# Gated cross-attention, two routed expert layers and slot attention

A Trainium2 kernel in raw Bass, and a series of changes to it. Each change is traced through the code, then its result is given.

The kernel runs one program per engine, and the engines meet only through counted semaphores. Cross-attention walks a list of active query tiles and key blocks whose length is computed on chip: the tensor engine makes scores in `ps` banks 0 and 1, the scalar engine exponentiates them, and the vector engine keeps a running maximum, sum and accumulator. A second loop over `tiles` projects the results, one `ps` bank per tile, and the vector engine multiplies them by the mask `keep` and adds them to `xT`. A routed expert layer, slot attention with a gated recurrent update and a second routed expert layer follow, each behind a layer norm `ln(k)`. Chains of vector steps count up one semaphore through `step`, which waits for the running count unless `wait=False` is given.

## The inputs

The reference program's inputs, by name, type and shape:

~~~text
x: float32 [16, 56, 128]
ctx_1024: float32 [16, 1500, 128]
mask_BxS2_bk0: bool [16, 1500]
mask_BxS_bk0: bool [16, 56]
g_xattn: float32 [2]
g_ffn: float32 [2]
L0_xattn_Wq: float32 [128, 1024]
L0_xattn_Wkv: float32 [128, 2048]
L0_xattn_Wout: float32 [1024, 128]
L0_xattn_bout: float32 [128]
L0_ffn_input_ids: int32 [2, 64]
L0_ffn_gate_w: float32 [16, 128]
L0_ffn_gate_b: float32 [16]
L0_ffn_w13: float32 [16, 128, 128]
L0_ffn_w2: float32 [16, 128, 64]
L0_ffn_w13_s: float32 [128, 128]
L0_ffn_w2_s: float32 [128, 64]
L1_xattn_Wq: float32 [128, 128]
L1_xattn_Wk: float32 [128, 128]
L1_xattn_Wv: float32 [128, 128]
L1_xattn_gru_wih: float32 [384, 128]
L1_xattn_gru_whh: float32 [384, 128]
L1_xattn_gru_bih: float32 [384]
L1_xattn_gru_bhh: float32 [384]
L1_xattn_slot_norm_w: float32 [128]
L1_xattn_input_norm_w: float32 [128]
L1_ffn_gate_w: float32 [128, 32]
L1_ffn_gate_b: float32 [32]
L1_ffn_w1: float32 [32, 128, 512]
L1_ffn_b1: float32 [32, 512]
L1_ffn_w2: float32 [32, 512, 128]
L1_ffn_b2: float32 [32, 128]
~~~

## The kernel

This version passes the check below. Parts that the changes do not touch are left out, as marked.

~~~python
from contextlib import ExitStack
import concourse.bass as bass
from concourse import mybir
F32 = mybir.dt.float32
BF16 = mybir.dt.bfloat16
I32 = mybir.dt.int32
U32 = mybir.dt.uint32
U8 = mybir.dt.uint8
ALU = mybir.AluOpType
ACT = mybir.ActivationFunctionType
AX = mybir.AxisListType
B, S, D, M = 16, 56, 128, 1500
T = B * S
HALF = T // 2
NT = T // 128
H, DH = 16, 64
QT = 128 // H
TILES = S // QT
BT = B * TILES
KB, KN = 4, M // 4
KP, KC = 125, 3
ITEMS = BT * KB
BIG = 1e30
NOTHING = BT
UNUSED = BT + 1
KEY_BUFS = 4
AHEAD = 2
E0, F0, TOP0, ROUTE = 16, 64, 4, 2.5
PAIRS = E0 // 2
PARTS = 96
CP, CC = 125, 12
GB = 8
GROUPS = B // GB
QB = GB // 2
QS = QB * S
ITERS = 3
HB = 2 * QB
CH = CC // 2
LOOK = 3
PHASES = 2 * ITERS
KW = 129
WIDE = 96
E1, F1, TOP1, CAP = 32, 512, 2, 68
FC = F1 // 128
SLOTS = E1 * CAP
ST = SLOTS // 128
YC = (ST + 3) // 4
TRASH = SLOTS
EARLY = 8
def build_program(nc, t):
    with ExitStack() as ctx:
        def sb(name, shape, dt=F32):
            return ctx.enter_context(nc.sbuf_tensor(name, shape, dt))
        def sem(name):
            return ctx.enter_context(nc.semaphore(name))
# ... lines 56 to 74 left out
        G = folded[:, 0:H * 128].rearrange("p (h j) -> p h j", h=H)
        MO = folded[:, H * 128:].rearrange("p (h j) -> p h j", h=H)
        MS = sb("MS", [128, 128])
# ... lines 78 to 156 left out
        def carve(n, where="region"):
            tile = {"region": region, "work": work, "early": early, "early_rest": early_rest}[where]
            used[where] += n
            assert used[where] <= tile.shape[1]
            return tile[:, used[where] - n:used[where]]
# ... lines 162 to 184 left out
        P = [carve(KN, "work") for _ in range(2)]
        PT = carve(KC * 128, "work").rearrange("p (c r) -> p c r", c=KC)
# ... lines 187 to 202 left out
        A = [carve(CC * S, "work").rearrange("p (c s) -> p c s", c=CC) for _ in range(2)]
# ... lines 204 to 221 left out
        ps = ctx.enter_context(nc.psum_tensor("ps", [128, 8, 512], F32))
# ... lines 223 to 347 left out
        xe_ev = sem("xe_ev")
        h_mm = sem("h_mm")
        h_b = sem("h_b")
        h_ok = sem("h_ok")
        ye_mm = sem("ye_mm")
        ye_ok = sem("ye_ok")
        yt_mm = sem("yt_mm")
        yt_ev = sem("yt_ev")
        out_s = sem("out_s")
        xe_dram = t["xe_scratch"]
        ys_dram = t["ys_scratch"]
        block = ctx.enter_context(nc.Block())
        def half(h):
            return slice(h * HALF, (h + 1) * HALF)
        def bcast(ap, n):
            return ap.unsqueeze(len(ap.shape)).to_broadcast([*ap.shape, n])
        def by_tile(ap):
            return ap.rearrange("p (b t q) -> p t b q", t=TILES, q=QT)
        def over_tiles(ap):
            return ap.unsqueeze(1).to_broadcast([ap.shape[0], NT, ap.shape[1]])
        def phases(eng, phase):
            for g in range(GROUPS):
                phase(g, 0, g * PHASES)
                with eng.Fori(0, ITERS - 1) as it:
                    for w in (1, 2):
                        phase(g, w, eng.snap(it * 2 + (g * PHASES + w)))
                phase(g, PHASES - 1, g * PHASES + PHASES - 1)
        def quad(g, k):
            return slice((g * 2 + k) * QS, (g * 2 + k + 1) * QS)
        def slot_rows_after(c):
            return (min((c + 1) * 512, SLOTS) - 1) // (4 * CAP) * 4 + 3
        def expert_rows_after(c):
            return 4 * c - 6
        def loads_next(g, w):
            return w == 0 or (w == PHASES - 1 and g + 1 < GROUPS)
        def prepares(g, w):
            return w < PHASES - 1 or g + 1 < GROUPS
        @block.sync
        def _(sp):
            sp.dma_start(xT[:, :], t["xT"]).then_inc(ld_x, 16)
            ctx_b = t["ctx"].rearrange("b (p c) d -> b p (c d)", p=CP)
            def load_batch(dst, b, done):
                for p0, p1 in ((0, 112), (112, CP)):
                    sp.dma_start(dst[p0:p1, :], ctx_b[bass.ds(b, 1), p0:p1, :].rearrange("a p c -> (a p) c")).then_inc(done, 16)
            load_batch(mctx[0], 0, ld_mctx[0])
            for dst, name in ((wqT, "wqT"), (wkT, "wkT")):
# ... lines 394 to 419 left out
            def load_item(j, k):
                blk = sp.value_load(item_blk[0:1, bass.ds(j, 1)], min_val=0, max_val=B * KB - 1)
                sp.wait_ge(s_mm, j + 1)
                sp.dma_start(ictxT[k], t["ctxT_blk"][bass.ds(blk, 1), :, :].rearrange("a p c -> (a p) c")).then_inc(ld_itemT[k], 16)
                sp.dma_start(mask_row[k][0:1, 0:KN], t["kv_blk"][bass.ds(blk, 1), :]).then_inc(ld_itemT[k], 16)
            with sp.Fori(0, (n + 1) // 2) as i:
                for k in range(2):
# ... lines 427 to 429 left out
            sp.wait_ge(ld_item[0], (n + 1) // 2 * 16 + 16)
            sp.wait_ge(x_new, 2)
            for g in range(GROUPS):
                for s in range(GB):
# ... lines 434 to 443 left out
            for part, (j0, j1) in enumerate(((0, 8), (8, ST))):
                sp.dma_start(xe[:, j0:j1, :], xe_dram[j0 * 128:j1 * 128, :].rearrange("(n p) d -> p n d", p=128)).then_inc(ld_xe[part], 16)
            for c in range(YC):
                sp.wait_ge(yt_ev, c + 1)
# ... lines 448 to 454 left out
        def _(gp):
# ... lines 456 to 467 left out
            gp.affine_select(out=bstep[:, :], in_=ones[:BT, 0:TILES - 1], compare_op=ALU.is_ge, fill=0.0,
                             base=-B, pattern=[[-B, TILES - 1]], channel_multiplier=1).then_inc(const, 1)
            gp.affine_select(out=key_sel[:, :, :], in_=key_sel[:, :, :], compare_op=ALU.not_equal, fill=1.0 / M,
                             base=0, pattern=[[1, B], [-1, B]], channel_multiplier=0).then_inc(const, 1)
            gp.iota(iota_e[:, :], pattern=[[1, E1]], base=0, channel_multiplier=0,
                    allow_small_or_imprecise_dtypes=True).then_inc(const, 1)
# ... lines 474 to 488 left out
            gp.memset(zero, 0.0).then_inc(const, 1)
            gp.memset(tilesT[:, :, T:T + 2 * QT], 0.0).then_inc(const, 1)
            gp.wait_ge(const, CONSTS - 1)
            gp.tensor_copy(before_b[:, :], before[:, :]).then_inc(const, 1)
# ... lines 493 to 510 left out
            def item_queries(j, k, loads):
                bt = gp.value_load(item_bt[0:1, bass.ds(j, 1)], min_val=0, max_val=BT)
                gp.wait_ge(ld_itemT[k], loads)
                gp.wait_ge(s_mm, j + 1)
                gp.tensor_copy(Qk[k].rearrange("p (h q) -> p h q", h=H), tilesT[:, :, bass.ds(bt * QT, QT)])
                gp.tensor_scalar(mask_b[k][0:1, 0:KN], mask_row[k][0:1, 0:KN], -1.0, BIG, ALU.add, ALU.mult).then_inc(q_tile, 1)
# ... lines 517 to 529 left out
            gp.wait_ge(pair_ok, 6)
            gp.wait_ge(x_new, 2)
            gp.memset(qT_all, 0.0).then_inc(q_pad, 1)
            gp.wait_ge(rk_sd, 1)
            def key_rms(g):
                for s in range(GB):
                    if g:
                        gp.wait_ge(u_mm, (g * PHASES - 2) * HB + 2 * s + 2)
                    gp.tensor_copy(keys[:, s, :, 128:KW], rms[:, g * GB + s, :].unsqueeze(2)).then_inc(key_col, 1)
            def slot_squares(u, k):
                gp.wait_ge(sl_ok, u + 1)
                gp.tensor_tensor(sq1, slots_x[:, k, :], slots_x[:, k, :], ALU.mult).then_inc(q_sq, 1)
            key_rms(0)
            gp.wait_ge(x_new, 4)
            gp.dma_start(early_w[:, :, :], t["w12"][:, 0:EARLY, :]).then_inc(ld_early, 16)
            slot_squares(0, 0)
            def phase(g, w, u):
                if prepares(g, w):
                    slot_squares(u + 1, 1 - w % 2)
                if w == PHASES - 1 and g + 1 < GROUPS:
                    key_rms(g + 1)
# ... lines 551 to 568 left out
            def ln(k):
                for h in range(2):
                    act.wait_ge(ln_cent, 2 * k + h + 1)
                    act.activation(sq[:, half(h)], cen[:, half(h)], ACT.Square).then_inc(ln_sq, 1)
                act.wait_ge(ln_var, k + 1)
                act.activation(ln_s[:, :], ps[:, 2, 0:NT], ACT.Sqrt, bias=eps_ln[:, :]).then_inc(ln_sd, 1)
# ... lines 575 to 577 left out
            def squares(i, k, b):
                act.wait_ge(ld_mctx[k], i * 32 + 32)
                act.wait_ge(key_ss, b + 1)
                act.activation(msq[k % 2][:CP, :], mctx[k][:CP, :], ACT.Square).then_inc(key_sq, 1)
# ... lines 582 to 588 left out
            def head_queries(b):
                for h in range(2):
                    act.wait_ge(qa_mm, b * 2 + (h + 1))
                    act.copy(tilesT[:, bass.ds(b, 1), half(h)], ps[:, h, 0:HALF].unsqueeze(1)).then_inc(qa_ev, 1)
# ... lines 593 to 602 left out
            def probabilities(j, k):
                act.wait_ge(m_neg, j + 1)
                act.activation(rescale[:, bass.ds(j, 1)], m_before[:, k:k + 1], ACT.Exp, bias=m_minus[:, k:k + 1])
                act.activation(P[k], ps[:, k, 0:KN], ACT.Exp, bias=m_minus[:, k:k + 1],
                               accum_out=l_block[:, bass.ds(j, 1)]).then_inc(p_exp, 1)
            def keep_result(j):
                dst = act.value_load(item_dst[0:1, bass.ds(j, 1)], min_val=0, max_val=UNUSED)
                act.wait_ge(ot_mm, j + 1)
                act.copy(tilesT[:, :, bass.ds(dst * QT, QT)], ps[:, 4, 0:128].rearrange("p (h q) -> p h q", h=H)).then_inc(ot_ev, 1)
            def load_rows(j, k):
                blk = act.value_load(item_blk[0:1, bass.ds(j, 1)], min_val=0, max_val=B * KB - 1)
                act.dma_start(ictx[k][:KP, :, :], t["ctx_blk"][bass.ds(blk, 1), :, :].rearrange("a (p c) d -> (a p) c d", c=KC)).then_inc(ld_item[k], 16)
# ... lines 615 to 654 left out
            def gates_of(v):
                act.wait_ge(gate_mm, v + 1)
                act.activation(rt, ps[:, 0, 0:QS], ACT.Tanh, bias=hb[:, 0:1], scale=0.5).then_inc(gru_t, 1)
                act.activation(zt, ps[:, 0, QS:2 * QS], ACT.Tanh, bias=hb[:, 1:2], scale=0.5).then_inc(gru_t, 1)
            def candidate_of(v):
                act.wait_ge(gru_v, v * 2 + 2)
                act.activation(nt, tmp, ACT.Tanh, bias=bih[:, 2:3]).then_inc(gru_n, 1)
            def slot_rms(u):
                act.wait_ge(q_var, u + 1)
                act.activation(rstd1, ps[:, 0, 0:QS], ACT.Sqrt, bias=eps_rms[:, :]).then_inc(q_sd, 1)
# ... lines 665 to 691 left out
            def expert_rows(c):
                w = min(512, SLOTS - 512 * c)
                act.wait_ge(xe_mm, c + 1)
                act.copy(xeT[:, 512 * c:512 * c + w], ps[:, 4 + c % 2, 0:w]).then_inc(xe_ev, 1)
            expert_rows(0)
            expert_rows(1)
            def slot_rows(c):
                j0, j1 = 4 * c, min(4 * c + 4, ST)
                act.wait_ge(yt_mm, c + 1)
                act.copy(ysr[:, j0:j1, :].rearrange("p n d -> p (n d)"), ps[:, 6 + c % 2, 0:(j1 - j0) * 128]).then_inc(yt_ev, 1)
# ... lines 702 to 716 left out
        def _(v):
            def ln(k):
                for h in range(2):
                    v.wait_ge(ln_mean, 2 * k + h + 1)
                    v.tensor_tensor(cen[:, half(h)], xT[:, half(h)], ps[:, h, 0:HALF], ALU.subtract).then_inc(ln_cent, 1)
                v.wait_ge(ln_sd, k + 1)
                v.reciprocal(ln_s[:, :], ln_s[:, :]).then_inc(ln_rec, 1)
                v.wait_ge(ln_rec, k + 1)
                diag = rstd.rearrange("p (n d) -> p n d", n=NT)
                for j0, j1 in ((0, 4), (4, NT)):
                    v.tensor_tensor(diag[:, j0:j1, :], ident[:, :].unsqueeze(1).to_broadcast([128, j1 - j0, 128]),
                                    bcast(ln_s[:, j0:j1], 128), ALU.mult).then_inc(ln_diag, 1)
                for h in range(2):
                    v.wait_ge(ln_bc, 2 * k + h + 1)
                    v.tensor_tensor(xln[:, half(h)], cen[:, half(h)], ps[:, h, 0:HALF], ALU.mult).then_inc(ln_out, 1)
            def chain(signal):
                count = [0]
                def step(ins, wait=True):
                    count[0] += 1
                    ins.then_inc(signal, 1)
                    if wait:
                        v.wait_ge(signal, count[0])
                step.count = count
                return step
# ... lines 741 to 750 left out
            def key_squares(b, k):
                v.wait_ge(key_sq, b + 1)
                v.tensor_reduce(sumsq[:, bass.ds(b, 1), :], msq[k][:CP, :].rearrange("p (a c d) -> p a c d", a=1, d=D),
                                AX.X, ALU.add).then_inc(key_ss, 1)
            for b in range(2):
                key_squares(b, b % 2)
            step = chain(plan)
            v.wait_ge(ld_mask, 16 * (TILES + 1))
            step(v.tensor_copy(keepq[:, :], qm8[:, :]))
            step(v.tensor_reduce(act_q[:, :], keepq[:, :], AX.X, ALU.max))
# ... lines 761 to 778 left out
            for b in range(KB):
                step(v.tensor_scalar(lists_w[:, b, 1:2], btidx[:, :], float(KB), float(b), ALU.mult, ALU.add), wait=False)
                step(v.tensor_scalar(lists_w[:, b, 3:4], bidx[:, :], -1.0, float(TILES), ALU.mult, ALU.add), wait=False)
                step(v.tensor_copy(first_w[:, b, :], firstc[:, b:b + 1].to_broadcast([BT, 128])), wait=False)
            step(v.scalar_tensor_tensor(btidx[:, :], btidx[:, :], float(TILES), bidx[:, :], ALU.mult, ALU.add))
            for b in range(KB):
                step(v.tensor_scalar(lists_w[:, b, 0:1], btidx[:, :], -float(NOTHING), None, ALU.add), wait=False)
                step(v.tensor_scalar(lists_w[:, b, 2:3], btidx[:, :], -float(UNUSED), lastc[:, b:b + 1], ALU.add, ALU.mult))
            assert step.count[0] == PLAN_LISTS
# ... lines 788 to 790 left out
            for b in range(KB):
                v.tensor_scalar(hot_r[b][:BT, :], iota_r[:BT, :], rank[:, b:b + 1], active[:, b:b + 1],
                                ALU.is_equal, ALU.mult).then_inc(plan_hot, 1)
            key_squares(5, 1)
            v.tensor_tensor(keep_d[:BT, :].rearrange("p (b t q) -> p t b q", t=TILES, q=QT),
                            bcast(ident[:BT, 0:BT].rearrange("p (t b) -> p t b", t=TILES), QT),
                            keepq[:, :].unsqueeze(1).unsqueeze(1).to_broadcast([BT, TILES, B, QT]), ALU.mult).then_inc(plan_hot, 1)
            key_squares(6, 0)
            v.wait_ge(fold_ev, 8)
            v.tensor_reduce(MS[:, :], MO.rearrange("p h j -> p j h"), AX.X, ALU.add).then_inc(fold_sum, 1)
            for b in (7, 8):
                key_squares(b, b % 2)
# ... lines 803 to 807 left out
            step(v.tensor_scalar(first_neg[:, 0:ITEMS], ps[:, 6, 0:ITEMS], -BIG, None, ALU.mult))
            v.tensor_scalar(item_n[:, :], ps[0:1, 2, 1:3], 1.0, None, ALU.max).then_inc(items_ok, 1)
            key_squares(9, 1)
            with v.Fori(5, B // 2) as i:
# ... lines 812 to 815 left out
            def block_maximum(j, k):
                v.wait_ge(s_mm, j + 3)
                v.scalar_tensor_tensor(m_before[:, k:k + 1], m_run[:, :], not_first[:, bass.ds(j, 1)],
                                       first_neg[:, bass.ds(j, 1)], ALU.mult, ALU.add).then_inc(m_prev, 1)
                v.tensor_reduce(m_block[:, k:k + 1], ps[:, k, 0:KN], AX.X, ALU.max).then_inc(s_max, 1)
                v.wait_ge(m_prev, j + 1)
                v.wait_ge(s_max, j + 1)
                v.tensor_tensor(m_run[:, :], m_block[:, k:k + 1], m_before[:, k:k + 1], ALU.max).then_inc(m_new, 1)
                v.wait_ge(m_new, j + 1)
                v.tensor_scalar(m_minus[:, k:k + 1], m_run[:, :], -1.0, None, ALU.mult).then_inc(m_neg, 1)
            def accumulate(j):
                v.wait_ge(p_exp, j + 1)
                v.scalar_tensor_tensor(l_run[:, :], l_run[:, :], rescale[:, bass.ds(j, 1)], l_block[:, bass.ds(j, 1)],
                                       ALU.mult, ALU.add).then_inc(l_ok, 1)
                v.wait_ge(l_ok, j + 1)
                v.reciprocal(l_inv[:, :], l_run[:, :]).then_inc(rl_ok, 1)
                v.wait_ge(o_mm, j + 3)
                v.scalar_tensor_tensor(acc, acc, rescale[:, bass.ds(j, 1)], ps[:, 3, 0:128],
                                       ALU.mult, ALU.add).then_inc(acc_ok, 1)
                v.wait_ge(acc_ok, j + 1)
                v.wait_ge(rl_ok, j + 1)
                v.tensor_scalar(On, acc, l_inv[:, :], None, ALU.mult).then_inc(on_ok, 1)
            v.wait_ge(ld_small, 16 * SMALL)
            v.tensor_scalar(hb[:, :], bih[:, :], 0.5, None, ALU.mult).then_inc(hb_ok, 1)
            v.wait_ge(hb_ok, 1)
            v.scalar_tensor_tensor(hb[:, :], bhh[:, :], 0.5, hb[:, :], ALU.mult, ALU.add).then_inc(hb_ok, 1)
            v.tensor_scalar(wkey_s[:, :], wkey[:, :], float(D) ** -0.5, None, ALU.mult).then_inc(hb_ok, 1)
            keep, base, part = cen, sq, rstd
            v.wait_ge(gates_ok, 1)
            v.wait_ge(keep_mm, 1)
            step = chain(y_keep)
            step(v.tensor_tensor(gate_bout[:, :], bout[:, :], gates[:, 0:1], ALU.mult), wait=False)
            for h in range(2):
                step(v.tensor_scalar(keep[:, half(h)], ps[:, 5 + h, 0:HALF], gates[:, 0:1], None, ALU.mult), wait=(h == 1))
            step(v.tensor_scalar(base, keep, -1.0, gates[:, 0:1], ALU.mult, ALU.add), wait=False)
            n = v.value_load(item_n[0:1, 0:1], min_val=1, max_val=ITEMS)
            tiles = v.value_load(item_n[0:1, 1:2], min_val=1, max_val=TILES)
            for k in range(AHEAD):
                block_maximum(k, k)
            with v.Fori(0, (n + 1) // 2) as i:
                for k in range(2):
                    j = v.snap(i * 2 + k)
                    block_maximum(j + AHEAD, k)
                    accumulate(j)
            v.wait_ge(mean_mm, 1)
            v.tensor_copy(meanT[:, :], ps[:, 7, 0:B]).then_inc(mean_ev, 1)
            base3 = base.rearrange("p (b s) -> p b s", b=B)
            v.wait_ge(ymean_mm, 1)
            step(v.tensor_copy(ymean[:, :], ps[:, 7, 0:B]))
            step(v.tensor_tensor(base3, base3, bcast(ymean[:, :], S), ALU.mult))
            step(v.scalar_tensor_tensor(xT[:, :], base, gate_bout[:, :], xT[:, :], ALU.add, ALU.add))
            assert step.count[0] == Y_KEEP + 3
            with v.Fori(0, tiles) as i:
                tile = bass.ds(TILES - 1 - i, 1)
                y = ps[:, bass.ds(i, 1), 0:B * QT].rearrange("p t (b q) -> p t b q", b=B)
                v.wait_ge(y_mm, i + 1)
                v.tensor_tensor(by_tile(part)[:, tile, :, :], y, by_tile(keep)[:, tile, :, :], ALU.mult).then_inc(y_keep, 1)
                v.wait_ge(y_keep, i * 2 + (Y_KEEP + 4))
                v.tensor_tensor(by_tile(xT[:, :])[:, tile, :, :], by_tile(xT[:, :])[:, tile, :, :],
                                by_tile(part)[:, tile, :, :], ALU.add).then_inc(y_keep, 1)
            v.wait_ge(y_keep, tiles * 2 + (Y_KEEP + 3))
            v.sem_inc(x_new, 2)
            ln(1)
            step = chain(rt0)
            v.wait_ge(sc0_ok, 1)
            step(v.tensor_tensor(bi0[:, :, :], sc0[:, :, :], over_tiles(gb0[:, :]), ALU.add))
            for j in range(NT):
                step(v.max(top8[:, j, :], bi0[:, j, :]), wait=j == NT - 1)
            for j in range(NT):
                step(v.max_index(idx8[:, j, :], top8[:, j, :], bi0[:, j, :]), wait=j == NT - 1)
            step(v.tensor_copy(idxf[:, :, :], idx8[:, :, :]))
            step(v.tensor_tensor(msk[:, :, :], over_tiles(iota_e[:, 0:E0]), bcast(idxf[:, :, 0], E0), ALU.is_equal))
            for k in range(1, TOP0):
                step(v.tensor_tensor(hot[:, :, :], over_tiles(iota_e[:, 0:E0]), bcast(idxf[:, :, k], E0), ALU.is_equal))
                step(v.tensor_tensor(msk[:, :, :], msk[:, :, :], hot[:, :, :], ALU.add))
            step(v.tensor_tensor(msk[:, :, :], msk[:, :, :], sc0[:, :, :], ALU.mult))
            step(v.tensor_reduce(den[:, :], msk[:, :, :], AX.X, ALU.add))
            step(v.reciprocal(den[:, :], den[:, :]))
            step(v.tensor_scalar(den[:, :], den[:, :], ROUTE, None, ALU.mult))
            step(v.tensor_tensor(msk[:, :, :], msk[:, :, :], bcast(den[:, :], E0), ALU.mult))
            v.wait_ge(pair_ok, 6)
            for r in range(0, PARTS, 32):
                step(v.tensor_copy(parts[:, :, r:r + E0], msk[:, :, :]))
                if r + 32 < PARTS:
                    step(v.tensor_tensor(msk[:, :, :], msk[:, :, :], parts[:, :, r:r + E0], ALU.subtract))
            v.sem_inc(comb_ok, 1)
            v.wait_ge(rk_sd, 1)
            v.reciprocal(rkey[:, :, :], rms[:, :, :]).then_inc(rk_ok, 1)
            v.wait_ge(combT_mm, 1)
            for h in range(2):
                v.tensor_copy(combT[:PARTS, half(h)], ps[:PARTS, 6 + h, 0:HALF]).then_inc(combT_ok, 1)
            for j in range(2 * (PAIRS + 1)):
                p = 128 if j // 2 < PAIRS else F0
                v.wait_ge(e0_act, j + 1)
                if j >= 2:
                    v.wait_ge(e0_y, j - 1)
                v.tensor_tensor(hh[j % 2][:p, :], sg[j % 2][:p, :], ps[:p, 2 * (j % 2) + 1, 0:HALF], ALU.mult).then_inc(e0_up, 1)
                v.wait_ge(e0_up, j + 1)
                if j // 2 < PAIRS:
                    v.wait_ge(e0_share, j + 1)
                    v.tensor_tensor(hh[j % 2], hh[j % 2], ps[:, 6 + j % 2, 0:HALF], ALU.mult).then_inc(e0_h, 1)
            v.wait_ge(e0_y, 2 * (PAIRS + 1))
            for h in range(2):
                v.scalar_tensor_tensor(xT[:, half(h)], ps[:, 4 + h, 0:HALF], gates[:, 2:3], xT[:, half(h)],
                                       ALU.mult, ALU.add).then_inc(x_new, 1)
            v.wait_ge(x_new, 4)
            ln(2)
            v.wait_ge(rk_ok, 1)
            v.wait_ge(ln_out, 6)
            v.wait_ge(hb_ok, 3)
            def maxima(g, k, u, m):
                (s, h), a, b, n = divmod(m, 2), m // 2 % 2, g * GB + k * QB + m // 2, u * HB + m
                c = slice(h * CH, (h + 1) * CH)
                v.wait_ge(a_mm, n + 1)
                v.tensor_reduce(mx[:, a, c], ps[:CP, 2 + 2 * a + h, 0:CH * S].rearrange("p (c s) -> p c s", s=S),
                                AX.X, ALU.max).then_inc(a_max, 1)
                v.wait_ge(a_max, n + 1)
                v.scalar_tensor_tensor(nb[:, a, c], mx[:, a, c], -1.0, rkey[:, b, c], ALU.mult, ALU.mult).then_inc(a_neg, 1)
            def attention(g, k, u, m):
                (s, h), a, b, n = divmod(m, 2), m // 2 % 2, g * GB + k * QB + m // 2, u * HB + m
                c = slice(h * CH, (h + 1) * CH)
                v.wait_ge(a_exp, n + 1)
                v.reciprocal(rs[:, a, c], sm[:, a, c]).then_inc(a_rec, 1)
                v.wait_ge(a_rec, n + 1)
                v.tensor_tensor(rs[:, a, c], rs[:, a, c], rkey[:, b, c], ALU.mult).then_inc(a_w, 1)
                v.wait_ge(a_w, n + 1)
                v.tensor_tensor(A[a][:CP, c, :], A[a][:CP, c, :], bcast(rs[:, a, c], S), ALU.mult).then_inc(a_att, 1)
            def update(u, s):
                n, a = u * QB + s, s % 2
                v.wait_ge(u_mm, u * HB + (2 * s + 2))
                v.tensor_scalar(zr[:, a, :], ps[:S, 6 + a, 128:KW], 1e-6, None, ALU.add).then_inc(z_add, 1)
                v.wait_ge(z_add, n + 1)
                v.reciprocal(zr[:, a, :], zr[:, a, :]).then_inc(z_rec, 1)
                v.wait_ge(z_rec, n + 1)
                v.tensor_scalar(UnN[:S, s, :], ps[:S, 6 + a, 0:128], zr[:, a, :], None, ALU.mult).then_inc(un_ok, 1)
            def gru_inputs(v_):
                v.wait_ge(ut_mm, v_ + 1)
                v.tensor_scalar(Un, ps[:, 1, 0:QS], wkey[:, 0:1], None, ALU.mult).then_inc(u_ok, 1)
                v.tensor_scalar(hn, ps[:, 1, QS:2 * QS], bhh[:, 2:3], None, ALU.add).then_inc(hn_ok, 1)
            def gru_candidate(v_):
                v.wait_ge(hn_ok, v_ + 1)
                v.wait_ge(gru_t, v_ * 2 + 2)
                v.scalar_tensor_tensor(tmp, rt, 1.0, hn, ALU.add, ALU.mult).then_inc(gru_v, 1)
                v.wait_ge(gru_v, v_ * 2 + 1)
                v.scalar_tensor_tensor(tmp, tmp, 0.5, ps[:, 1, 0:QS], ALU.mult, ALU.add).then_inc(gru_v, 1)
            def gru_slots_new(v_, k, dst):
                v.wait_ge(gru_n, v_ + 1)
                v.tensor_tensor(rt, slots_x[:, k, :], nt, ALU.subtract).then_inc(gru_new, 1)
                v.wait_ge(gru_new, v_ * 2 + 1)
                v.scalar_tensor_tensor(rt, zt, 1.0, rt, ALU.add, ALU.mult).then_inc(gru_new, 1)
                v.wait_ge(gru_new, v_ * 2 + 2)
                return v.scalar_tensor_tensor(dst, rt, 0.5, nt, ALU.mult, ALU.add)
            def finish(v_, g, k):
                gru_slots_new(v_, k, tmp).then_inc(gru_last, 1)
                v.wait_ge(gru_last, g * 2 + k + 1)
                v.scalar_tensor_tensor(xT[:, quad(g, k)], tmp, gates[:, 1:2], xT[:, quad(g, k)], ALU.mult, ALU.add).then_inc(x_new, 1)
            def slot_norm(u, k):
                v.wait_ge(q_sd, u + 1)
                v.reciprocal(rstd1, rstd1).then_inc(q_rec, 1)
                v.wait_ge(q_rec, u + 1)
                v.scalar_tensor_tensor(sn, slots_x[:, k, :], wslot[:, 0:1], rstd1, ALU.mult, ALU.mult).then_inc(q_sn, 1)
            def queries(u, k):
                v.wait_ge(q_mm, u + 1)
                v.tensor_scalar(qT[:, k, 0:QS], ps[:, 1, 0:QS], wkey_s[:, :], None, ALU.mult).then_inc(q_ok, 1)
            v.tensor_copy(slots_x[:, 0, :], xln[:, quad(0, 0)]).then_inc(sl_ok, 1)
            v.wait_ge(sl_ok, 1)
# ... lines 982 to 1024 left out
            finish(last, GROUPS - 1, 1)
            v.wait_ge(x_new, 4 + 2 * GROUPS)
            ln(3)
            step = chain(rt1)
# ... lines 1029 to 1037 left out
            for j in range(NT):
                step(v.max(top8[:, j, :], pr[:, j, :]), wait=j == NT - 1)
            for j in range(NT):
                step(v.max_index(idx8[:, j, :], top8[:, j, :], pr[:, j, :]), wait=j == NT - 1)
            step(v.tensor_copy(idxf[:, :, :], idx8[:, :, :]))
            for k in range(TOP1):
# ... lines 1044 to 1064 left out
            for e in range(E1):
# ... lines 1066 to 1068 left out
                v.tensor_tensor(hx[e % 2][:, :, :], ps[:, e % 2, 0:FC * CAP].rearrange("p (c n) -> p c n", c=FC),
                                bcast(b1T[:, e, :], CAP), ALU.add).then_inc(h_b, 1)
                if e % 4 == 3:
                    g = e // 4
                    v.wait_ge(ye_mm, e + 1)
                    v.tensor_tensor(ysT[:, 4 * g * CAP:4 * (g + 1) * CAP].rearrange("p (c n) -> p c n", c=4),
                                    ps[:, 2 + g % 2, 0:4 * CAP].rearrange("p (c n) -> p c n", c=4),
                                    bcast(b2T[:, 4 * g:4 * g + 4], CAP), ALU.add).then_inc(ye_ok, 1)
            v.wait_ge(st_xe, 16 * TOP1 * NT)
            for j in range(NT):
# ... lines 1079 to 1085 left out
        def _(pe):
            def ln(k):
                for h in range(2):
                    if k:
                        pe.wait_ge(x_new, 4 + 2 * GROUPS if k == 3 else 2 * k - 1 + h)
                    pe.matmul(ps[:, h, 0:HALF], mean_w[:, :], xT[:, half(h)], start=True, stop=True).then_inc(ln_mean, 1)
                for j in range(NT):
                    pe.wait_ge(ln_sq, 2 * k + (1 if (j + 1) * 128 <= HALF else 2))
                    mm = pe.matmul(ps[:, 2, j:j + 1], sq[:, j * 128:(j + 1) * 128], mean_w[:, 0:1], start=True, stop=True)
                mm.then_inc(ln_var, 1)
                for h in range(2):
                    pe.wait_ge(ln_diag, 2 * k + h + 1)
                    pe.wait_ge(ln_cent, 2 * k + 2)
                    pe.matmul(ps[:, h, 0:HALF], ones[:, :], rstd[:, half(h)], start=True, stop=True).then_inc(ln_bc, 1)
            pe.wait_ge(const, CONSTS)
            pe.wait_ge(ld_x, 16)
# ... lines 1102 to 1112 left out
                    mm.then_inc(fold_mm, 1)
            pe.wait_ge(fold_ev, 8)
            pe.wait_ge(ln_out, 2)
            for b in range(B):
                pe.wait_ge(key_add3, b + 2)
                pe.matmul(ps[:B, 3, 0:CC // 4 * 128], key_sel[:, b, :], padd[b % 2][:CP, :],
                          start=(b == 0), stop=(b == B - 1), skip_group_check=True).then_inc(key_sum, 1)
                for h in range(2):
                    if b:
                        pe.wait_ge(qa_ev, 2 * b - 1 + h)
                    pe.matmul(ps[:, h, 0:HALF], G[:, b, :], xln[:, half(h)], start=True, stop=True).then_inc(qa_mm, 1)
                if b == 3:
                    pe.wait_ge(plan_rs, 1)
                    pe.matmul(ps[:BT, 2, 0:1], before[:BT, 0:BT], rowsum[:, :], start=True, stop=True).then_inc(plan_rank, 1)
                    pe.matmul(ps[0:1, 2, 1:2], ones[:BT, 0:1], rowsum[:, :], start=True, stop=True).then_inc(plan_rank, 1)
                if b == 6:
                    pe.wait_ge(plan_hot, KB)
                    pe.wait_ge(plan, PLAN_LISTS)
                    for bank, col, items, left in ((4, 0, ITEMS, lambda b: lists_w[:, b, 0:1]),
                                                   (5, 0, ITEMS, lambda b: lists_w[:, b, 1:2]),
                                                   (2, 8, ITEMS, lambda b: lists_w[:, b, 2:3]),
                                                   (2, 2, 1, lambda b: lists_w[:, b, 3:4]),
                                                   (6, 0, ITEMS, lambda b: first_w[:, b, :])):
                        rows = 128 if bank == 6 else 1
                        for blk in range(KB):
                            mm = pe.matmul(ps[:rows, bank, col:col + items], left(blk), hot_r[blk][:BT, 0:items],
                                           start=(blk == 0), stop=(blk == KB - 1))
                    mm.then_inc(plan_list, 1)
            pe.wait_ge(items_ok, 1)
            pe.wait_ge(plan_hot, KB + 1)
            for h in range(2):
                mm = pe.matmul(ps[:, 5 + h, 0:HALF], ones[:BT, :], keep_d[:BT, half(h)], start=True, stop=True)
            mm.then_inc(keep_mm, 1)
            def item_scores(j, k, loads):
                pe.wait_ge(ld_itemT[k], loads)
                pe.wait_ge(q_tile, j + 1)
                pe.matmul(ps[:, k, 0:KN], Qk[k], ictxT[k], start=True, stop=False)
                pe.matmul(ps[:, k, 0:KN], ones_b[0:1, :], mask_b[k][0:1, 0:KN], start=False, stop=True).then_inc(s_mm, 1)
            def transpose_result(j):
                pe.wait_ge(on_ok, j + 1)
                pe.wait_ge(ot_ev, j + 1)
                pe.matmul(ps[:, 4, 0:128], On, ident[:, :], start=True, stop=True).then_inc(ot_mm, 1)
            n = pe.value_load(item_n[0:1, 0:1], min_val=1, max_val=ITEMS)
            tiles = pe.value_load(item_n[0:1, 1:2], min_val=1, max_val=TILES)
            for k in range(AHEAD):
                item_scores(k, k, 32)
            with pe.Fori(0, (n + 1) // 2) as i:
                for k in range(2):
                    j = pe.snap(i * 2 + k)
                    pe.wait_ge(p_exp, j + 1)
                    for c in range(KC):
                        mm = pe.transpose(ps[:KP, 2, c * 128:(c + 1) * 128],
                                          P[k].rearrange("p (m c) -> p c m", c=KC)[:, c, :], ident[:, :])
                    mm.then_inc(pt_mm, 1)
                    item_scores(j + AHEAD, k, i * 32 + 64)
                    transpose_result(j)
                    pe.wait_ge(pt_ev, j + 1)
                    pe.wait_ge(ld_item[k], i * 16 + 16)
                    for c in range(KC):
                        mm = pe.matmul(ps[:, 3, 0:128], PT[:KP, c, :], ictx[k][:KP, c, :], start=(c == 0), stop=(c == KC - 1))
                    mm.then_inc(o_mm, 1)
            last = pe.snap((n + 1) // 2 * 2)
            transpose_result(last)
            pe.wait_ge(mean_ev, 1)
            pe.matmul(ps[:, 7, 0:B], mean_rows[:, :], ident[:B, 0:B], start=True, stop=True).then_inc(mean_mm, 1)
            pe.wait_ge(fold_sum, 1)
            pe.wait_ge(mean_ev, 2)
            pe.wait_ge(ot_ev, last + 2)
            pe.wait_ge(p_exp, last + AHEAD)
            pe.wait_ge(y_keep, Y_KEEP)
            pe.matmul(ps[:, 7, 0:B], MS[:, :], meanT[:, :], start=True, stop=True).then_inc(ymean_mm, 1)
            with pe.Fori(0, tiles) as i:
                tile = bass.ds(pe.snap(TILES - 1 - i), 1)
                for head in range(H):
                    mm = pe.matmul(ps[:, bass.ds(i, 1), 0:B * QT], MO[:, head, :],
                                   by_tile(tilesT[:, head, 0:T])[:, tile, :, :],
                                   start=(head == 0), stop=(head == H - 1))
                mm.then_inc(y_mm, 1)
            ln(1)
            pe.wait_ge(ld_small, 16 * SMALL)
            pe.wait_ge(ln_out, 4)
            for j in range(NT):
                mm = pe.matmul(ps[:, 4, j * E0:(j + 1) * E0], xln[:, j * 128:(j + 1) * 128], gw0[:, :], start=True, stop=True)
            mm.then_inc(lg0_mm, 1)
            def hidden(j):
                pair, h = divmod(j, 2)
                p = 128 if pair < PAIRS else F0
                if j >= 2:
                    pe.wait_ge(e0_up, j - 1)
                for g in range(2):
                    w = w13[:, g, pair * 2 * F0:(pair + 1) * 2 * F0] if pair < PAIRS else ws[:, g * F0:(g + 1) * F0]
                    mm = pe.matmul(ps[:p, 2 * (j % 2) + g, 0:HALF], w, xln[:, half(h)], start=True, stop=True)
                mm.then_inc(e0_mm, 1)
            def shares(j):
                pair, h = divmod(j, 2)
                if pair < PAIRS:
                    if j >= 2:
                        pe.wait_ge(e0_h, j - 1)
                    pe.matmul(ps[:, 6 + j % 2, 0:HALF], pair_sel[:PARTS, pair, :], combT[:PARTS, half(h)],
                              start=True, stop=True).then_inc(e0_share, 1)
# ... lines 1213 to 1225 left out
            def down(j):
                pair, h = divmod(j, 2)
                if pair < PAIRS:
                    pe.wait_ge(e0_h, j + 1)
                else:
                    pe.wait_ge(e0_up, j + 1)
                w, x = (w2p[:, pair, :], hh[j % 2]) if pair < PAIRS else (w2s[:, :], hh[j % 2][:F0, :])
                pe.matmul(ps[:, 4 + h, 0:HALF], w, x, start=(pair == 0), stop=(pair == PAIRS),
                          skip_group_check=True).then_inc(e0_y, 1)
# ... lines 1235 to 1279 left out
            def gru_gates(v_):
                pe.wait_ge(u_ok, v_ + 1)
                for gate in range(2):
                    pe.matmul(ps[:, 0, gate * QS:(gate + 1) * QS], F1w[:, gate * D:(gate + 1) * D], Un,
                              start=False, stop=True, skip_group_check=True)
                pe.wait_ge(hn_ok, v_ + 1)
                pe.matmul(ps[:, 1, 0:QS], F1w[:, 2 * D:3 * D], Un, start=True, stop=True).then_inc(gate_mm, 1)
            def slot_var(u):
                pe.wait_ge(q_sq, u + 1)
                pe.matmul(ps[:, 0, 0:QS], mean_w[:, :], sq1, start=True, stop=True).then_inc(q_var, 1)
            def queries(u):
                pe.wait_ge(q_sn, u + 1)
                pe.matmul(ps[:, 1, 0:QS], G1[:, :], sn, start=True, stop=True).then_inc(q_mm, 1)
# ... lines 1293 to 1334 left out
            def expert_rows(c):
                pe.wait_ge(ld_xe[c // 2 and 1], 16)
                if c >= 2:
                    pe.wait_ge(xe_ev, c - 1)
                for j in range(4 * c, min(4 * c + 4, ST)):
                    mm = pe.transpose(ps[:, 4 + c % 2, j % 4 * 128:(j % 4 + 1) * 128], xe[:, j, :], ident[:, :])
                mm.then_inc(xe_mm, 1)
            expert_rows(0)
            expert_rows(1)
            def weights(e):
                return early_w[:, e, :] if e < EARLY else late_w[:, e - EARLY, :]
# ... lines 1346 to 1358 left out
            def result(e):
                g = e // 4
                if e % 4 == 0 and g >= 2:
                    pe.wait_ge(ye_ok, g - 1)
                pe.wait_ge(h_ok, e + 1)
                for c in range(FC):
                    mm = pe.matmul(ps[:, 2 + g % 2, e % 4 * CAP:e % 4 * CAP + WIDE], weights(e)[:, F1 + c * 128:F1 + (c + 1) * 128],
                                   hT[e % 2][:, c * CAP:c * CAP + WIDE], start=(c == 0), stop=(c == FC - 1))
                mm.then_inc(ye_mm, 1)
            def slot_rows(c):
                pe.wait_ge(ye_ok, slot_rows_after(c) // 4 + 1)
                if c >= 2:
                    pe.wait_ge(yt_ev, c - 1)
                for j in range(4 * c, min(4 * c + 4, ST)):
                    mm = pe.transpose(ps[:, 6 + c % 2, j % 4 * 128:(j % 4 + 1) * 128], ysT[:, j * 128:(j + 1) * 128], ident[:, :])
                mm.then_inc(yt_mm, 1)
# ... lines 1375 to 1390 left out
SMALL = 20
CONSTS = 27
PLAN_LISTS = 38
Y_KEEP = 4
def kernel(**inputs):
# ... lines 1396 to 1400 left out
    def heads(w):
        return w.T.reshape(H // 2, 2 * DH, D).transpose(1, 0, 2)
# ... lines 1403 to 1445 left out
    tensors = {k: nc.dram_tensor(f"in_{k}", v.shape, U8 if v.dtype == bool else _mybir.dt.from_np(v.dtype),
                                 kind="ExternalInput").ap()
               for k, v in arrays.items()}
    tensors["xe_scratch"] = nc.dram_tensor("xe_scratch", (SLOTS + TOP1 * T, D), _mybir.dt.float32).ap()
    tensors["ys_scratch"] = nc.dram_tensor("ys_scratch", (SLOTS, D), _mybir.dt.float32).ap()
    tensors["out"] = nc.dram_tensor("out_x", (T, D), _mybir.dt.float32, kind="ExternalOutput").ap()
# ... lines 1452 to 1455 left out
~~~

## The check

Each version is built for the chip and then run in the instruction-level simulator with its race detector on. The run must end, and the outputs must be finite and agree with the reference within bounds. A version can fail by a data race (a PSUM bank conflict among them), a semaphore race, a deadlock, NaN or inf, wrong values, a read of memory that it has not written, or a refusal by the build. The simulator fills memory that was never written with NaN and refuses most reads of bytes that still belong to an earlier tile.

## Change 1, to the kernel above

~~~diff
--- before.py
+++ after.py
@@ -1128,14 +1128,11 @@
                 if b == 6:
                     pe.wait_ge(plan_hot, KB)
                     pe.wait_ge(plan, PLAN_LISTS)
-                    for bank, col, items, left in ((4, 0, ITEMS, lambda b: lists_w[:, b, 0:1]),
-                                                   (5, 0, ITEMS, lambda b: lists_w[:, b, 1:2]),
-                                                   (2, 8, ITEMS, lambda b: lists_w[:, b, 2:3]),
-                                                   (2, 2, 1, lambda b: lists_w[:, b, 3:4]),
-                                                   (6, 0, ITEMS, lambda b: first_w[:, b, :])):
+                    for bank, col, left in ((4, 0, lambda b: lists_w[:, b, 0:1]), (5, 0, lambda b: lists_w[:, b, 1:2]),
+                                            (2, 8, lambda b: lists_w[:, b, 2:3]), (6, 0, lambda b: first_w[:, b, :])):
                         rows = 128 if bank == 6 else 1
                         for blk in range(KB):
-                            mm = pe.matmul(ps[:rows, bank, col:col + items], left(blk), hot_r[blk][:BT, 0:items],
+                            mm = pe.matmul(ps[:rows, bank, col:col + ITEMS], left(blk), hot_r[blk][:BT, :],
                                            start=(blk == 0), stop=(blk == KB - 1))
                     mm.then_inc(plan_list, 1)
             pe.wait_ge(items_ok, 1)
~~~

The diff removes the matmul group that multiplies `lists_w[:, b, 3:4]` into column 2 of `ps` bank 2, and gives the remaining groups the full width of `hot_r`. Two things are to be checked: whether every `ps` element that the `tensor_scalar` into `item_n` reads has been written with its count, and whether `hot_r[blk][:BT, :]` is exactly `ITEMS` columns wide.

`v.tensor_scalar(item_n[:, :], ps[0:1, 2, 1:3], 1.0, None, ALU.max)` reads columns 1 and 2 of bank 2. Column 1 is written at `b == 3` by `pe.matmul(ps[0:1, 2, 1:2], ones[:BT, 0:1], rowsum[:, :], start=True, stop=True)`. Column 2 got `TILES` minus `bidx` of the first listed item from the deleted group. The four groups left write banks 4, 5 and 6, and columns 8 to 455 of bank 2.

Column 2 keeps old bytes. `ln` writes `ps[:, 2, j:j + 1]` for j from 0 to 6, and `pe.wait_ge(ln_out, 2)` puts its first pass before this loop. A starting matmul clears status bits and no data, says the Trainium skill's PSUM page. `tiles` is therefore no count of the lists. Both engines load the same value, so their loops agree and end, but `TILES - 1 - i` walks down from 6 for a meaningless number of trips. A leftover near one visits tile 6 alone, and lower tiles never get `part` added to `xT`.

The width of `hot_r[blk][:BT, :]` does not bear on this: no width fills column 2.

Verdict: it gives wrong values.

Result: the version gave wrong values.

~~~text
output 0 (16, 56, 128): relative error 2.654e-02 (under 2e-2 is asked for); farthest at (5, 45, 1): 1.7148548364639282 for -3.527223587036133
~~~

## Change 2, to the kernel above

~~~diff
--- before.py
+++ after.py
@@ -884,10 +884,10 @@
             for j in range(NT):
                 step(v.max_index(idx8[:, j, :], top8[:, j, :], bi0[:, j, :]), wait=j == NT - 1)
             step(v.tensor_copy(idxf[:, :, :], idx8[:, :, :]))
-            step(v.tensor_tensor(msk[:, :, :], over_tiles(iota_e[:, 0:E0]), bcast(idxf[:, :, 0], E0), ALU.is_equal))
+            step(v.tensor_tensor(msk[:, :, :], over_tiles(iota_e[:, 0:E0]), bcast(idxf[:, :, 0], E0), ALU.is_equal), wait=False)
             for k in range(1, TOP0):
                 step(v.tensor_tensor(hot[:, :, :], over_tiles(iota_e[:, 0:E0]), bcast(idxf[:, :, k], E0), ALU.is_equal))
-                step(v.tensor_tensor(msk[:, :, :], msk[:, :, :], hot[:, :, :], ALU.add))
+                step(v.tensor_tensor(msk[:, :, :], msk[:, :, :], hot[:, :, :], ALU.add), wait=k == TOP0 - 1)
             step(v.tensor_tensor(msk[:, :, :], msk[:, :, :], sc0[:, :, :], ALU.mult))
             step(v.tensor_reduce(den[:, :], msk[:, :, :], AX.X, ALU.add))
             step(v.reciprocal(den[:, :], den[:, :]))
@@ -899,8 +899,6 @@
                 if r + 32 < PARTS:
                     step(v.tensor_tensor(msk[:, :, :], msk[:, :, :], parts[:, :, r:r + E0], ALU.subtract))
             v.sem_inc(comb_ok, 1)
-            v.wait_ge(rk_sd, 1)
-            v.reciprocal(rkey[:, :, :], rms[:, :, :]).then_inc(rk_ok, 1)
             v.wait_ge(combT_mm, 1)
             for h in range(2):
                 v.tensor_copy(combT[:PARTS, half(h)], ps[:PARTS, 6 + h, 0:HALF]).then_inc(combT_ok, 1)
@@ -914,6 +912,9 @@
                 if j // 2 < PAIRS:
                     v.wait_ge(e0_share, j + 1)
                     v.tensor_tensor(hh[j % 2], hh[j % 2], ps[:, 6 + j % 2, 0:HALF], ALU.mult).then_inc(e0_h, 1)
+                if j == 4:
+                    v.wait_ge(rk_sd, 1)
+                    v.reciprocal(rkey[:, :, :], rms[:, :, :]).then_inc(rk_ok, 1)
             v.wait_ge(e0_y, 2 * (PAIRS + 1))
             for h in range(2):
                 v.scalar_tensor_tensor(xT[:, half(h)], ps[:, 4 + h, 0:HALF], gates[:, 2:3], xT[:, half(h)],
~~~

The diff drops some waits between the steps that build `msk` from `hot`, and moves the `rkey` reciprocal into the expert loop at `j == 4`. Two things are to be checked: whether each overwrite of `hot` is ordered after the `ALU.add` that reads its previous contents, and whether `rk_sd` can arrive at `j == 4` and `rk_ok` still precedes every use of `rkey`.

On `rt0`, `bi0` is step 1, the seven `v.max` are 2 to 8, the seven `v.max_index` 9 to 15 and the `idxf` copy 16. The first `is_equal` into `msk` is step 17, unwaited. The `hot` step for k == 1 is step 18 and waits for 18, which covers both. The `ALU.add` for k == 1 is step 19 and reads `hot`; `wait=k == TOP0 - 1` is false there, since `TOP0` is 4. The next instruction, step 20, writes all of `hot` for k == 2.

The last wait in front of step 20 is for 18, so nothing orders its write after step 19's read. The wait for 20 stands behind the write. Queue order does not replace it: the Trainium skill's VectorE page calls the drain between instructions a start-to-start gap and no data fence. Steps 21 and 22 repeat the fault.

`rkey` is in order. `j == 4` occurs once in 18 trips, `rk_ok` still gets one increment, and `v.wait_ge(rk_ok, 1)` stands after `ln(2)`, before `maxima` and `attention`.

Verdict: it fails with a data race.

Result: the version failed with a data race.

~~~text
RaceCondition: Single-core race (core 0)
WRITE(hot) without proper synchronization with prior op READ(hot) which is DVE instruction #285, but this WRITE is only synchronized with DVE instructions through #284.
Prior Instruction I-2491 : DVE TensorTensor wait:S[rt0]>=18 out=[dt.float32@msk_set:[[112, 128], [1, 112]]] in=[dt.float32@msk_set:[[112, 128], [1, 112]], dt.float32@hot_set:[[112, 128], [1, 112]]] op=AluOpType.add  update:S[rt0]++1
Current Instruction I-2492 : DVE TensorTensor out=[dt.float32@hot_set:[[112, 128], [1, 112]]] in=[dt.float32@iota_e_set:[[32, 128], [0, 7], [1, 16]], dt.float32@idxf_set+2:[[56, 128], [8, 7], [0, 16]]] op=AluOpType.is_equal  update:S[rt0]++1
~~~

## Change 3, to the kernel above

~~~diff
--- before.py
+++ after.py
@@ -857,24 +857,28 @@
                     j = v.snap(i * 2 + k)
                     block_maximum(j + AHEAD, k)
                     accumulate(j)
+            keep, base, part = cen, sq, rstd
             v.wait_ge(mean_mm, 1)
             v.tensor_copy(meanT[:, :], ps[:, 7, 0:B]).then_inc(mean_ev, 1)
+            v.wait_ge(gates_ok, 1)
+            step = chain(y_keep)
+            step(v.tensor_tensor(gate_bout[:, :], bout[:, :], gates[:, 0:1], ALU.mult), wait=False)
+            v.wait_ge(keep_mm, 1)
+            for h in range(2):
+                step(v.tensor_scalar(keep[:, half(h)], ps[:, h, 0:HALF], gates[:, 0:1], None, ALU.mult), wait=(h == 1))
+            step(v.tensor_scalar(base, keep, -1.0, gates[:, 0:1], ALU.mult, ALU.add))
             base3 = base.rearrange("p (b s) -> p b s", b=B)
             v.wait_ge(ymean_mm, 1)
             step(v.tensor_copy(ymean[:, :], ps[:, 7, 0:B]))
             step(v.tensor_tensor(base3, base3, bcast(ymean[:, :], S), ALU.mult))
-            step(v.scalar_tensor_tensor(xT[:, :], base, gate_bout[:, :], xT[:, :], ALU.add, ALU.add))
-            assert step.count[0] == Y_KEEP + 3
-            with v.Fori(0, tiles) as i:
-                tile = bass.ds(TILES - 1 - i, 1)
-                y = ps[:, bass.ds(i, 1), 0:B * QT].rearrange("p t (b q) -> p t b q", b=B)
-                v.wait_ge(y_mm, i + 1)
-                v.tensor_tensor(by_tile(part)[:, tile, :, :], y, by_tile(keep)[:, tile, :, :], ALU.mult).then_inc(y_keep, 1)
-                v.wait_ge(y_keep, i * 2 + (Y_KEEP + 4))
-                v.tensor_tensor(by_tile(xT[:, :])[:, tile, :, :], by_tile(xT[:, :])[:, tile, :, :],
-                                by_tile(part)[:, tile, :, :], ALU.add).then_inc(y_keep, 1)
-            v.wait_ge(y_keep, tiles * 2 + (Y_KEEP + 3))
-            v.sem_inc(x_new, 2)
+            step(v.scalar_tensor_tensor(base, base, gate_bout[:, :], xT[:, :], ALU.add, ALU.add))
+            v.wait_ge(rk_sd, 1)
+            v.reciprocal(rkey[:, :, :], rms[:, :, :]).then_inc(rk_ok, 1)
+            for h in range(2):
+                v.wait_ge(y_mm, h + 1)
+                step(v.tensor_tensor(part[:, half(h)], ps[:, 5 + h, 0:HALF], keep[:, half(h)], ALU.mult))
+                v.tensor_tensor(xT[:, half(h)], part[:, half(h)], base[:, half(h)], ALU.add).then_inc(x_new, 1)
+            v.wait_ge(x_new, 2)
             ln(1)
             step = chain(rt0)
             v.wait_ge(sc0_ok, 1)
@@ -1172,17 +1176,18 @@
                         mm = pe.matmul(ps[:, 3, 0:128], PT[:KP, c, :], ictx[k][:KP, c, :], start=(c == 0), stop=(c == KC - 1))
                     mm.then_inc(o_mm, 1)
             last = pe.snap((n + 1) // 2 * 2)
+            results, scored = pe.snap(last + 2), pe.snap(last + AHEAD)
             transpose_result(last)
             pe.wait_ge(mean_ev, 1)
             pe.matmul(ps[:, 7, 0:B], mean_rows[:, :], ident[:B, 0:B], start=True, stop=True).then_inc(mean_mm, 1)
             pe.wait_ge(fold_sum, 1)
             pe.wait_ge(mean_ev, 2)
-            pe.wait_ge(ot_ev, last + 2)
-            pe.wait_ge(p_exp, last + AHEAD)
-            pe.wait_ge(y_keep, Y_KEEP)
             pe.matmul(ps[:, 7, 0:B], MS[:, :], meanT[:, :], start=True, stop=True).then_inc(ymean_mm, 1)
             with pe.Fori(0, tiles) as i:
                 tile = bass.ds(pe.snap(TILES - 1 - i), 1)
+                pe.wait_ge(ot_ev, results)
+                pe.wait_ge(p_exp, scored)
+                pe.wait_ge(y_keep, Y_KEEP)
                 for head in range(H):
                     mm = pe.matmul(ps[:, bass.ds(i, 1), 0:B * QT], MO[:, head, :],
                                    by_tile(tilesT[:, head, 0:T])[:, tile, :, :],
~~~

The diff repeats the `keep` and `base` steps behind the item loop, replaces the per-tile output loop with two half-width passes, and moves three tensor-engine waits into its tile loop. Two things are to be checked: whether `ps[:, h, 0:HALF]` holds the mask that `keep_mm` announces, and whether `ps[:, 5 + h, 0:HALF]` holds half `h` of the projection once `y_mm` reaches `h + 1`.

`keep_mm` is raised after `pe.matmul(ps[:, 5 + h, 0:HALF], ones[:BT, :], keep_d[:BT, half(h)], start=True, stop=True)`, in banks 5 and 6. The added steps read banks 0 and 1, where `item_scores` leaves scores. `y_mm` counts trips that fill 128 columns of bank `i`, so h + 1 says nothing of banks 5 and 6. Both faults spoil values.

Ordering breaks sooner. The diff adds the `keep` and `base` steps behind the item loop but has no minus line for the block in front of it. That block still raises `y_keep` four times: `gate_bout`, two halves of `keep`, `base`. The added `step = chain(y_keep)` starts again at `count = [0]`. Its `keep` writes are its counts 2 and 3, raising `y_keep` to 6 and 7, yet the wait behind them is for 3.

That wait is already met, so `base` reads `keep` with nothing holding it behind the new writes. The Trainium skill's VectorE page states that such a read-after-write without a semaphore can be stale.

Verdict: it fails with a data race.

Result: the version failed with a data race.

~~~text
RaceCondition: Single-core race (core 0)
READ(ln_tiles) without proper synchronization with prior op WRITE(ln_tiles) which is DVE instruction #254, but this READ is only synchronized with DVE instructions through #251.
Prior Instruction I-2403 : DVE TensorScalarPtr wait:S[keep_mm]>=1 out=[dt.float32@ln_tiles_set:[[2688, 128], [1, 448]]] in=[dt.float32@ps_set:[[4096, 128], [1, 448]], dt.float32@gates_set:[[4, 128], [1, 1]]] op0=AluOpType.mult reverse0=False op1=AluOpType.bypass reverse1=False apply_transpose=False is_tensor_scalar_addr=False is_scalar_tensor_tensor=False is_tensor_tensor_scan=False negate_second_output=False  update:S[y_keep]++1
[cut]
~~~

## Change 4, to the kernel above

~~~diff
--- before.py
+++ after.py
@@ -363,6 +363,7 @@
             return ap.unsqueeze(len(ap.shape)).to_broadcast([*ap.shape, n])
         def by_tile(ap):
             return ap.rearrange("p (b t q) -> p t b q", t=TILES, q=QT)
+        y_banks = ps[:, 5:7, :].rearrange("p k c -> p (k c)")
         def over_tiles(ap):
             return ap.unsqueeze(1).to_broadcast([ap.shape[0], NT, ap.shape[1]])
         def phases(eng, phase):
@@ -849,7 +850,6 @@
                 step(v.tensor_scalar(keep[:, half(h)], ps[:, 5 + h, 0:HALF], gates[:, 0:1], None, ALU.mult), wait=(h == 1))
             step(v.tensor_scalar(base, keep, -1.0, gates[:, 0:1], ALU.mult, ALU.add), wait=False)
             n = v.value_load(item_n[0:1, 0:1], min_val=1, max_val=ITEMS)
-            tiles = v.value_load(item_n[0:1, 1:2], min_val=1, max_val=TILES)
             for k in range(AHEAD):
                 block_maximum(k, k)
             with v.Fori(0, (n + 1) // 2) as i:
@@ -865,9 +865,10 @@
             step(v.tensor_tensor(base3, base3, bcast(ymean[:, :], S), ALU.mult))
             step(v.scalar_tensor_tensor(xT[:, :], base, gate_bout[:, :], xT[:, :], ALU.add, ALU.add))
             assert step.count[0] == Y_KEEP + 3
+            tiles = v.value_load(item_n[0:1, 1:2], min_val=1, max_val=TILES)
             with v.Fori(0, tiles) as i:
                 tile = bass.ds(TILES - 1 - i, 1)
-                y = ps[:, bass.ds(i, 1), 0:B * QT].rearrange("p t (b q) -> p t b q", b=B)
+                y = y_banks[:, bass.ds(i * B * QT, B * QT)].rearrange("p (t b q) -> p t b q", t=1, b=B)
                 v.wait_ge(y_mm, i + 1)
                 v.tensor_tensor(by_tile(part)[:, tile, :, :], y, by_tile(keep)[:, tile, :, :], ALU.mult).then_inc(y_keep, 1)
                 v.wait_ge(y_keep, i * 2 + (Y_KEEP + 4))
@@ -1153,7 +1154,6 @@
                 pe.wait_ge(ot_ev, j + 1)
                 pe.matmul(ps[:, 4, 0:128], On, ident[:, :], start=True, stop=True).then_inc(ot_mm, 1)
             n = pe.value_load(item_n[0:1, 0:1], min_val=1, max_val=ITEMS)
-            tiles = pe.value_load(item_n[0:1, 1:2], min_val=1, max_val=TILES)
             for k in range(AHEAD):
                 item_scores(k, k, 32)
             with pe.Fori(0, (n + 1) // 2) as i:
@@ -1177,15 +1177,13 @@
             pe.matmul(ps[:, 7, 0:B], mean_rows[:, :], ident[:B, 0:B], start=True, stop=True).then_inc(mean_mm, 1)
             pe.wait_ge(fold_sum, 1)
             pe.wait_ge(mean_ev, 2)
+            pe.matmul(ps[:, 7, 0:B], MS[:, :], meanT[:, :], start=True, stop=True).then_inc(ymean_mm, 1)
             pe.wait_ge(ot_ev, last + 2)
-            pe.wait_ge(p_exp, last + AHEAD)
             pe.wait_ge(y_keep, Y_KEEP)
-            pe.matmul(ps[:, 7, 0:B], MS[:, :], meanT[:, :], start=True, stop=True).then_inc(ymean_mm, 1)
-            with pe.Fori(0, tiles) as i:
-                tile = bass.ds(pe.snap(TILES - 1 - i), 1)
+            with pe.Fori(0, pe.value_load(item_n[0:1, 1:2], min_val=1, max_val=TILES)) as i:
                 for head in range(H):
-                    mm = pe.matmul(ps[:, bass.ds(i, 1), 0:B * QT], MO[:, head, :],
-                                   by_tile(tilesT[:, head, 0:T])[:, tile, :, :],
+                    mm = pe.matmul(y_banks[:, bass.ds(i * B * QT, B * QT)], MO[:, head, :],
+                                   by_tile(tilesT[:, head, 0:T])[:, bass.ds(TILES - 1 - i, 1), :, :],
                                    start=(head == 0), stop=(head == H - 1))
                 mm.then_inc(y_mm, 1)
             ln(1)
~~~

The diff packs the per-tile output projections into `y_banks`, loads `tiles` later, issues the `ymean_mm` matmul earlier and drops the `p_exp` wait. Two things are to be checked: whether the vector engine's reads of one tile are kept apart from matmuls writing the next into the same bank, and whether the last `probabilities` reads of banks 0 and 1 precede the matmuls of `ln(1)`.

One tile takes `B * QT` = 128 columns, and a bank holds 512 fp32 columns. `y_banks` starts at bank 5, so trips 0 to 3 fill bank 5 and trips 4 to 6 fill bank 6. The tensor engine raises `y_mm` after the sixteenth head of a trip and goes on to the next trip; its loop body holds no wait on the vector engine. The vector engine waits with `v.wait_ge(y_mm, i + 1)` and then reads its 128 columns.

At `y_mm` = 1 the vector engine reads columns 0 to 127 of bank 5 on all partitions while the matmuls of trip 1 write columns 128 to 255 of the same bank. The wait orders the read after trip 0 only. The Trainium skill's PSUM page makes two engines on one bank and quadrant a collision even at disjoint columns, with wrong data for the reader.

The other place comes later: `ln(1)` writes banks 0 and 1 only once `x_new` reaches 1, and the vector engine raises `x_new` behind its whole tile loop. Bank 5 is hit before that.

Verdict: it fails with a data race.

Result: the version failed with a data race.

~~~text
PsumBankConflict: PSUM bank conflict (core 0): DVE READ(ps) and the earlier PE WRITE(ps) both use PSUM bank 5, partitions 0-31, and nothing orders them: the earlier instruction is PE instruction #330 and engine DVE is only synchronized with PE instructions through #318. Two engines may not access one 2048-byte PSUM bank within the same 32-partition quadrant at the same time, reads included and whether or not their bytes overlap (here partitions 0-127 on PE and 0-127 on DVE): the bank is one single-ported RAM per partition and the hardware does not arbitrate. On trn2 the NEFF runs to completion and NRT reports TRAINIUM_NC_ERROR_TYPE_PSUM_COLLISION (NRT_EXEC_COMPLETED_WITH_ERR, code 1004), a colliding read can return corrupted data and a colliding Activation or DVE write is mostly dropped; measured for every pairing of a PE write, an Activation read or write and a DVE read or write in one block, clean across quadrants and across banks. Order the two with a semaphore wait, or put them on different banks. (neuron-cc's scheduler fences such pairs, in a pass concourse does not run; Tile serializes the accesses to each PSUM bank.)
[cut]
~~~

## Change 5, to the kernel above

~~~diff
--- before.py
+++ after.py
@@ -884,7 +884,7 @@
             for j in range(NT):
                 step(v.max_index(idx8[:, j, :], top8[:, j, :], bi0[:, j, :]), wait=j == NT - 1)
             step(v.tensor_copy(idxf[:, :, :], idx8[:, :, :]))
-            step(v.tensor_tensor(msk[:, :, :], over_tiles(iota_e[:, 0:E0]), bcast(idxf[:, :, 0], E0), ALU.is_equal))
+            step(v.tensor_tensor(msk[:, :, :], over_tiles(iota_e[:, 0:E0]), bcast(idxf[:, :, 0], E0), ALU.is_equal), wait=False)
             for k in range(1, TOP0):
                 step(v.tensor_tensor(hot[:, :, :], over_tiles(iota_e[:, 0:E0]), bcast(idxf[:, :, k], E0), ALU.is_equal))
                 step(v.tensor_tensor(msk[:, :, :], msk[:, :, :], hot[:, :, :], ALU.add))
@@ -899,8 +899,6 @@
                 if r + 32 < PARTS:
                     step(v.tensor_tensor(msk[:, :, :], msk[:, :, :], parts[:, :, r:r + E0], ALU.subtract))
             v.sem_inc(comb_ok, 1)
-            v.wait_ge(rk_sd, 1)
-            v.reciprocal(rkey[:, :, :], rms[:, :, :]).then_inc(rk_ok, 1)
             v.wait_ge(combT_mm, 1)
             for h in range(2):
                 v.tensor_copy(combT[:PARTS, half(h)], ps[:PARTS, 6 + h, 0:HALF]).then_inc(combT_ok, 1)
@@ -914,6 +912,9 @@
                 if j // 2 < PAIRS:
                     v.wait_ge(e0_share, j + 1)
                     v.tensor_tensor(hh[j % 2], hh[j % 2], ps[:, 6 + j % 2, 0:HALF], ALU.mult).then_inc(e0_h, 1)
+                if j == 4:
+                    v.wait_ge(rk_sd, 1)
+                    v.reciprocal(rkey[:, :, :], rms[:, :, :]).then_inc(rk_ok, 1)
             v.wait_ge(e0_y, 2 * (PAIRS + 1))
             for h in range(2):
                 v.scalar_tensor_tensor(xT[:, half(h)], ps[:, 4 + h, 0:HALF], gates[:, 2:3], xT[:, half(h)],
~~~

The diff drops the wait after the first `is_equal` into `msk`, and moves the `rkey` reciprocal into the expert loop at `j == 4`. Two things are to be checked: whether the wait after the first `hot` step also covers the `msk` write that the `ALU.add` reads, and whether `rk_sd` can arrive at `j == 4` and `rk_ok` still precedes every use of `rkey`.

On `rt0` the steps run 1 for `bi0`, 2 to 8 for `v.max`, 9 to 15 for `v.max_index` and 16 for `idxf`, which is waited for. The `is_equal` into `msk` is step 17. The `hot` step for k == 1 is step 18: it reads `iota_e` and `idxf`, writes `hot` and touches no `msk`. Its wait for 18 needs all eighteen increments, step 17's among them. The `ALU.add` that reads `msk` and `hot` stands behind that wait, and each later add keeps its own wait, so the next overwrite of `hot` is ordered too.

The version it starts from waits for `rk_sd` before `combT_mm`, so its producer needs nothing that the vector engine issues from there on. Moving the wait to `j == 4` only puts more vector work in front of it. The work moved ahead touches `combT`, `sg`, `hh` and `ps`, none of it `rkey`. `j == 4` occurs once in 18 trips, so `rk_ok` reaches 1, and `v.wait_ge(rk_ok, 1)` after `ln(2)` still precedes `maxima` and `attention`, which read `rkey`.

Verdict: it passes the check.

Result: the version passed the check.
